# A change to a kernel

A Trainium2 kernel in Tile for eight cores. Each change is traced through the code before it is run; then its result is given, and at the end why.

## The inputs

From the reference program:

~~~python
kernel_name = 'mk_hybrid_d1_jaxref_r4_710573'
~~~

The reference program's inputs, by name, type and shape, before any split over the cores:

~~~text
L0_attn_a_x: bfloat16 [16, 512, 256]
L0_attn_a_in_proj_w: bfloat16 [256, 1024]
L0_attn_a_in_proj_b: bfloat16 [1024]
L0_attn_a_conv_w: bfloat16 [512, 1, 4]
L0_attn_a_conv_b: bfloat16 [512]
L0_attn_a_x_proj_w: bfloat16 [512, 544]
L0_attn_a_x_proj_b: bfloat16 [544]
L0_attn_a_dt_proj_w: bfloat16 [16, 512]
L0_attn_a_dt_proj_b: bfloat16 [512]
L0_attn_a_D: bfloat16 [512]
L0_attn_a_out_proj_w: bfloat16 [512, 256]
L0_attn_a_out_proj_b: bfloat16 [256]
L0_attn_b_w_q: bfloat16 [256, 256]
L0_attn_b_w_k: bfloat16 [256, 256]
L0_attn_b_w_v: bfloat16 [256, 256]
L0_ffn_Wr: bfloat16 [256, 8]
L0_ffn_W1: bfloat16 [8, 256, 1024]
L0_ffn_b1: bfloat16 [8, 1024]
L0_ffn_W2: bfloat16 [8, 1024, 256]
L0_ffn_b2: bfloat16 [8, 256]
~~~

## The kernel

This version passes the check below. Lines that stand in the diff are not repeated here, as marked.

~~~python
import concourse.bass as bass
from concourse import mybir
BF = mybir.dt.bfloat16
F32 = mybir.dt.float32
ALU = mybir.AluOpType
AF = mybir.ActivationFunctionType
AX = mybir.AxisListType
DM, DI, NS, T, NB = 256, 512, 16, 512, 2
E, H, CAP = 8, 1024, 80
EPS = 1e-5
BIG = 30000.0
def input_shard_spec():
    return {"L0_attn_a_x": (("core_a", "core_b", "hbm"), None, None)}
class K:
    turn = 0
    tags, sfx = ["mA", "mB"], "A"
    def __init__(self, tc, ins, out):
        self.tc, self.nc, self.ins, self.out = tc, tc.nc, {k: v[:] for k, v in ins.items()}, out[:]
    def mm(self, out, lhsT, rhs, start=True, stop=True):
        self.nc.tensor.matmul(out, lhsT, rhs, start=start, stop=stop, skip_group_check=True)
    def act(self, out, in_, func, **kw):
        self.nc.scalar.activation(out, in_, func, **kw)
    def ptag(self):
        self.turn += 1
        return self.tags[self.turn % len(self.tags)]
    def ps(self):
        return self.psum.tile([128, 512], F32, name="mm", tag=self.ptag())
    def psb(self):
# ... lines 29 to 39 stand in the diff
        A = "L0_attn_a_"
        ld = nc.sync.dma_start
        self.x_in = []
        for b in range(NB):
            self.x_in.append(self.big.tile([128, 2, 2, DM], BF, name=f"xin{b}"))
        def load_x(b, eng):
            src = ins[A + "x"][b].rearrange("(h p r) c -> p r h c", h=2, p=128, r=2)
# ... lines 47 to 60 stand in the diff
        nc.scalar.dma_start(out=rows[12:16, :], in_=ins[A + "x_proj_b"][32:544].rearrange("(r p) -> r p", p=128))
        nc.scalar.dma_start(out=rows[16:20, :], in_=ins[A + "dt_proj_b"].rearrange("(r p) -> r p", p=128))
        nc.scalar.dma_start(out=rows[20:24, :], in_=ins[A + "D"].rearrange("(r p) -> r p", p=128))
        nc.scalar.dma_start(out=rows[24:25, :], in_=ins[A + "x_proj_b"][0:128].rearrange("(r p) -> r p", p=128))
        load_x(1, nc.sync)
        self.w_xp = c.tile([128, 4, 544], BF, name="w_xp")
        ld(out=self.w_xp[:], in_=ins[A + "x_proj_w"].rearrange("(k p) n -> p k n", p=128))
        self.w_dt = c.tile([128, DI], BF, name="w_dt")
        nc.gpsimd.memset(self.w_dt[:], 0.0)
        ld(out=self.w_dt[0:16, :], in_=ins[A + "dt_proj_w"])
        self.bbp = c.tile([128, NS], BF, name="bbp")
        nc.gpsimd.memset(self.bbp[:], 0.0)
        ld(out=self.bbp[0:1, :], in_=ins[A + "x_proj_b"][16:32].rearrange("(o n) -> o n", o=1))
        self.nhalf = c.tile([128, 4], F32, name="nhalf")
        nc.gpsimd.memset(self.nhalf[:], -0.5)
        self.row0 = self.masked("row0", ALU.not_equal, 0, 0.0, 1.0, [[0, 128]])
        p = self.psb()
# ... lines 78 to 111 stand in the diff
        self.w1 = self.big.tile([128, E, 2, H], BF, name="w1")
        for e in range(E):
            ld(out=self.w1[:, e], in_=ins["L0_ffn_W1"][e].rearrange("(k p) n -> p k n", p=128))
        self.lt = self.masked("lt", ALU.is_ge, 0, 0.0, 1.0, [[-1, 128]])
        self.le = self.masked("le", ALU.is_gt, 0, 0.0, 1.0, [[-1, 128]])
        self.ones = c.tile([128, 128], BF, name="ones")
# ... lines 118 to 128 stand in the diff
                for ck in range(2):
                    nc.tensor.transpose(p[:, dk * 256 + ck * 128 : dk * 256 + ck * 128 + 128], src[:, ck, dk * 128 : dk * 128 + 128], self.ident[:])
            nc.vector.tensor_copy(dst[:], p[:, 0:512].rearrange("p (a b) -> p a b", a=2))
        self.wqk = c.tile([128, 2, DM], BF, name="wqk")
        p = self.ps()
        for ck in range(2):
            for dk in range(2):
                self.mm(p[:, ck * 256 : ck * 256 + 256], wqT[:, dk, ck * 128 : ck * 128 + 128], wkT[:, dk, :], start=(ck == 0 and dk == 0), stop=(dk == 1))
        nc.vector.tensor_copy(self.wqk[:], p[:].rearrange("p (a b) -> p a b", a=2))
    def load_w2(self):
        self.w2 = []
        for e in range(E):
# ... lines 141 to 146 stand in the diff
        mv = pool.tile([128, 4, 2], F32, name="mv", tag="mv" + self.sfx)
        for j in range(4):
            nc.vector.bn_stats(st[:, j, :], x[:, j, :])
            nc.vector.bn_aggr(mv[:, j, :], st[:, j, :])
        rs = pool.tile([128, 4], F32, name="rs", tag="rs" + self.sfx)
        nc.vector.tensor_scalar(rs[:], mv[:, :, 1], EPS, None, ALU.add)
        nc.gpsimd.tensor_tensor(rs[:], rs[:], self.nhalf[:], ALU.pow)
        xn = pool.tile([128, 4, DM], BF, name="xn", tag="xn" + self.sfx, bufs=1)
# ... lines 155 to 161 stand in the diff
                nc.tensor.transpose(p[:, cc * 512 + j * 128 : cc * 512 + j * 128 + 128], xn[:, j, cc * 128 : cc * 128 + 128], self.ident[:])
        xnT = pool.tile([128, 2, T], BF, name="xnT", tag="xnT" + self.sfx, bufs=1)
        nc.vector.tensor_copy(xnT[:], p[:].rearrange("p (a b) -> p a b", a=2))
        return xn, xnT
    def buf(self, b, name, shape, off):
        if b == 0:
            return self.w2p.tile(shape, BF, name=name + "0", offset=off)
        tag = "xcs1" if off == 16384 else name + "1"
        return self.mp.tile(shape, BF, name=name + "1", tag=tag)
    def mamba_a(self, b):
        nc = self.nc
        m = self.mp
        S = self.st[b]
        x = self.x_in[b][:].rearrange("p r h c -> p (r h) c")
        xn, xnT = self.ln(x, self.sp)
# ... lines 177 to 187 stand in the diff
            taps = [[(1, 0), (0, 1), (1, 1), (0, 2)], [(0, 1), (1, 1), (0, 2), (1, 2)]]
            for r in range(2):
# ... lines 190 to 200 stand in the diff
        S = self.st[b]
        xcs = S["xcs"]
        xcf = xcs[:].rearrange("p d r k -> p d (r k)")
        p = self.ps()
        for k in range(4):
            self.mm(p[:], self.w_xp[:, k, 0:128], xcf[:, k, :], start=k == 0, stop=k == 3)
        ds = m.tile([128, T], BF, name="ds", tag="ds")
        nc.vector.tensor_scalar(ds[:], p[:], self.vec[:, 24:25], None, ALU.add)
        p = self.ps()
        for j in range(4):
            for k in range(4):
                self.mm(p[:, j * 16 : j * 16 + 16], xcf[:, k, j * 128 : j * 128 + 128], self.w_xp[:, k, 16:32], start=(j == 0 and k == 0), stop=False)
            self.mm(p[:, j * 16 : j * 16 + 16], self.row0[:], self.bbp[:], start=False)
        Bt = m.tile([128, 4, NS], BF, name="Bt", tag="Bt")
        nc.vector.tensor_copy(Bt[:], p[:, 0:64].rearrange("p (a b) -> p a b", a=4))
        Bs = m.tile([128, 2], F32, name="Bs", tag="Bs")
        nc.vector.tensor_reduce(Bs[:], Bt[:, 0:2, :], AX.X, ALU.add)
        dB = self.buf(b, "dB", [128, 4, NS, 128], 0)
        for j in range(4):
            nc.gpsimd.affine_select(out=dB[:, j], in_=Bt[:, j, :].unsqueeze(2).to_broadcast([128, NS, 128]), pattern=[[0, NS], [-1, 128]], compare_op=ALU.is_equal, fill=0.0, base=0, channel_multiplier=1)
# ... lines 221 to 238 stand in the diff
        vT = m.tile([128, 2, 2, DI], BF, name="vT", tag="vT", bufs=2)
        dT = m.tile([128, 2, DI], BF, name="dT", tag="dT", bufs=2)
        for r in range(3):
            p = self.psb()
            for h in range(2):
                for d in range(4):
                    src = v[:, d, r, h * 128 : h * 128 + 128] if r < 2 else dl[:, d, 1, h * 128 : h * 128 + 128]
                    nc.tensor.transpose(p[:, h * 512 + d * 128 : h * 512 + d * 128 + 128], src, self.ident[:])
            dst = vT[:, r] if r < 2 else dT[:]
            nc.vector.tensor_copy(dst, p[:].rearrange("p (a b) -> p a b", a=2))
        S.update(dB=dB, dS=dS, u=u, dl=dl, vT=vT, dT=dT)
    def mamba_c(self, b):
        nc = self.nc
        m = self.mp
        S = self.st[b]
        x, sz, dB, dS, u, dl, vT, dT = (S[k] for k in ("x", "sz", "dB", "dS", "u", "dl", "vT", "dT"))
        yg = self.buf(b, "yg", [128, 4, T], 16384)
        for dp in range(2):
            ys = []
            lam = m.tile([128, 2, 256], F32, name="lam", tag="lam")
            nc.vector.tensor_tensor(lam[:], dl[:, dp * 2 : dp * 2 + 2, 0, 0:256], dl[:, dp * 2 : dp * 2 + 2, 1, 0:256], ALU.add)
            nc.vector.memset(lam[:, :, 0:1], BIG)
            a1 = m.tile([128, 2, 256], BF, name="a1", tag="a1")
            self.act(a1[:], lam[:], AF.Exp, scale=-1.0)
            for dd in range(2):
                d = dp * 2 + dd
                y = self.psum.tile([128, 2, 256], F32, name="y", tag="y")
                self.mm(y[:].rearrange("p a b -> p (a b)"), self.ddiag[:, d, :], u[:, d, :], start=True, stop=False)
                for h in range(2):
# ... lines 268 to 277 stand in the diff
                nc.gpsimd.tensor_tensor(W[:], ee[:], vbc, ALU.mult)
                for i in range(2):
                    n = np_ * 2 + i
                    if i == 0:
                        self.act(ap[:, :, 0, :], lam[:], AF.Exp, scale=-float(n + 1))
                        nc.gpsimd.tensor_tensor(ap[:, :, 1, :], ap[:, :, 0, :], a1[:], ALU.mult)
                    self.act(ae[:, :, i, :], dl[:, dp * 2 : dp * 2 + 2, 0, 1:257], AF.Exp, scale=-float(n + 1))
                for dd in range(2):
                    d = dp * 2 + dd
                    c = self.psum.tile([128, 2, 256], F32, name="c", tag="c")
                    for h in range(2):
                        self.mm(c[:, :, h * 128 : h * 128 + 128], vT[:, 1, h, d * 128 : d * 128 + 128], dB[:, 2 + h, np_ * 2 : np_ * 2 + 2, :], start=h == 0, stop=False)
# ... lines 290 to 309 stand in the diff
                for d in range(4):
# ... lines 311 to 336 stand in the diff
        p = self.ps()
        first = True
        for r in range(2):
            for h in range(2):
                j = r * 2 + h
                terms = []
                for r2 in range(2):
                    if h == 1:
                        terms.append((self.ones, r2 * 2))
                    terms.append((self.le if r2 < r else self.lt, r2 * 2 + h))
                for i, (msk, j2) in enumerate(terms):
# ... lines 348 to 420 stand in the diff
                j = jp * 2 + jj
# ... lines 422 to 427 stand in the diff
                j = r * 2 + h
                nh = h + 1
                p = self.ps()
                pv = p[:].rearrange("p (r h k) -> p r h k", r=2, h=2)
                for cc in range(2):
# ... lines 433 to 456 stand in the diff
        with self.tc.collective(replica_groups=[list(range(8))], shared_outs=[every[:]], sems=1) as cc:
            (recv,) = cc.sems
            inc = cc.remote_dma_broadcast_einops(every[:], fin[:].rearrange("p a b -> p (a b)"), remote_sem=recv, repeat="R p f -> S p R f")
            cc.wait_inc(recv, inc, acquire=[every[:]])
        dst = self.out.rearrange("(R b) (h p r) c -> b r h p R c", b=NB, h=2, p=128, r=2)
        src = every[:].rearrange("p R (r h c) -> r h p R c", r=2, h=2)
# ... lines 463 to 508 stand in the diff
~~~

## The check

Each version is built for the chip and then run in the instruction-level simulator with its race detector on. The run must end, and the outputs must be finite and agree with the reference within bounds. A version can fail by a data race, a semaphore race, a deadlock, NaN or inf, wrong values, a read of memory that it has not written, or a refusal by the build. The simulator fills memory that was never written with NaN and refuses most reads of bytes that still belong to an earlier tile. Tile gives a tile its slot at its first write; tiles of one tag take their slots in the order in which the code first writes them, while other ready work may be reordered; a deadlock over slots is found when the kernel is built.

## Change 1, to the kernel above

~~~diff
--- before.py
+++ after.py
@@ -29,11 +29,16 @@
         return self.psum.tile([128, 1024], BF, name="mmb", tag=self.ptag())
     def masked(self, name, cmp, base, fill_in, fill, pat, shape=None, cm=1, dt=BF, src=None):
         nc = self.nc
-        t = self.const.tile(shape or [128, 128], dt, name=name)
+        t = src
         if src is None:
+            t = self.last = self.const.tile(shape or [128, 128], dt, name=name)
             nc.gpsimd.memset(t[:], fill_in)
         nc.gpsimd.affine_select(out=t[:], in_=t[:], pattern=pat, compare_op=cmp, fill=fill, base=base, channel_multiplier=cm)
         return t
+    def ft(self, name, shape, off, dt=BF):
+        return self.fp.tile(shape, dt, name=name, offset=off)
+    def st_(self, name, shape, dt=F32):
+        return self.sp.tile(shape, dt, name=name, tag=name + self.sfx, bufs=1)
     def setup(self):
         nc, ins = self.nc, self.ins
         c = self.const
@@ -47,14 +52,14 @@
             for r in range(2):
                 eng.dma_start(out=self.x_in[b][:, r, :, :], in_=src[:, r, :, :])
         load_x(0, nc.sync)
-        rows = self.tmp.tile([128, 128], BF, name="rows")
+        rows = self.ft("rows", [128, 128], 12288)
         nc.gpsimd.memset(rows[:], 0.0)
         self.ident = self.masked("ident", ALU.not_equal, 0, 0.0, 1.0, [[-1, 128]])
-        cw = self.tmp.tile([128, 4, 4], BF, name="cw")
+        cw = self.ft("cw", [128, 4, 4], 12544)
         nc.scalar.dma_start(out=rows[0:8, :], in_=ins[A + "in_proj_b"].rearrange("(r p) -> r p", p=128))
         nc.scalar.dma_start(out=cw[:], in_=ins[A + "conv_w"].rearrange("(d p) o k -> p d (o k)", p=128))
         nc.scalar.dma_start(out=rows[8:12, :], in_=ins[A + "conv_b"].rearrange("(r p) -> r p", p=128))
-        self.w_in = self.tmp.tile([128, 2, 2 * DI], BF, name="w_in")
+        self.w_in = self.ft("w_in", [128, 2, 2 * DI], 0)
         win = ins[A + "in_proj_w"].rearrange("(k p) n -> p k n", p=128)
         ld(out=self.w_in[:, :, 0:512], in_=win[:, :, 0:512])
         ld(out=self.w_in[:, :, 512:1024], in_=win[:, :, 512:1024])
@@ -78,34 +83,43 @@
         nc.tensor.transpose(p[:, 0:128], rows[:], self.ident[:])
         self.vec = c.tile([128, 32], F32, name="vec")
         nc.vector.tensor_copy(self.vec[:], p[:, 0:32])
-        cwf = self.tmp.tile([128, 4, 4], F32, name="cwf")
+        cwf = self.ft("cwf", [128, 4, 4], 12576, F32)
         nc.vector.tensor_copy(cwf[:], cw[:])
-        self.cdiag = self.tmp.tile([128, 4, 4, 128], BF, name="cdiag")
+        self.cdiag = self.ft("cdiag", [128, 4, 4, 128], 4096)
         self.ddiag = c.tile([128, 4, 128], BF, name="ddiag")
+        for d in range(4):
+            nc.gpsimd.tensor_scalar(self.ddiag[:, d, :], self.ident[:], self.vec[:, 20 + d : 21 + d], 0.0, ALU.mult, ALU.add)
         for d in range(4):
             for k in range(4):
                 nc.gpsimd.tensor_scalar(self.cdiag[:, d, k, :], self.ident[:], cwf[:, d, k : k + 1], 0.0, ALU.mult, ALU.add)
+        self.w_out = c.tile([128, 4, DM], BF, name="w_out")
+        ld(out=self.w_out[:], in_=ins[A + "out_proj_w"].rearrange("(k p) n -> p k n", p=128))
+        self.opb = c.tile([128, DM], BF, name="opb")
+        nc.gpsimd.memset(self.opb[:], 0.0)
+        ld(out=self.opb[0:1, :], in_=ins[A + "out_proj_b"].rearrange("(o n) -> o n", o=1))
     def setup2(self):
         nc, ins = self.nc, self.ins
         c = self.const
         A = "L0_attn_a_"
         ld = nc.sync.dma_start
-        for d in range(4):
-            nc.gpsimd.tensor_scalar(self.ddiag[:, d, :], self.ident[:], self.vec[:, 20 + d : 21 + d], 0.0, ALU.mult, ALU.add)
-        self.w_out = c.tile([128, 4, DM], BF, name="w_out")
-        ld(out=self.w_out[:], in_=ins[A + "out_proj_w"].rearrange("(k p) n -> p k n", p=128))
-        self.opb = c.tile([128, DM], BF, name="opb")
-        nc.gpsimd.memset(self.opb[:], 0.0)
-        ld(out=self.opb[0:1, :], in_=ins[A + "out_proj_b"].rearrange("(o n) -> o n", o=1))
         self.w_r = c.tile([128, 2, E], BF, name="w_r")
         ld(out=self.w_r[:], in_=ins["L0_ffn_Wr"].rearrange("(k p) n -> p k n", p=128))
-        self.b1p = c.tile([128, E, 128], BF, name="b1p")
-        nc.gpsimd.memset(self.b1p[:], 0.0)
-        ld(out=self.b1p[0:8, :, :], in_=ins["L0_ffn_b1"].rearrange("e (k p) -> k e p", p=128))
-        self.b2p = c.tile([128, DM], BF, name="b2p")
-        nc.gpsimd.memset(self.b2p[:], 0.0)
-        ld(out=self.b2p[0:8, :], in_=ins["L0_ffn_b2"])
-        self.w_q, self.w_k = [self.tmp.tile([128, 2, DM], BF, name=f"w_{n}") for n in "qk"]
+        rows = self.ft("rowsB", [128, 128], 12800)
+        nc.gpsimd.memset(rows[:], 0.0)
+        ld(out=rows[0:64, :], in_=ins["L0_ffn_b1"].rearrange("e (k p) -> (e k) p", p=128))
+        for cc in range(2):
+            ld(out=rows[64 + 8 * cc : 72 + 8 * cc, :], in_=ins["L0_ffn_b2"][:, cc * 128 : cc * 128 + 128])
+        p = self.psb()
+        nc.tensor.transpose(p[:, 0:128], rows[:], self.ident[:])
+        self.b1 = c.tile([128, E, 8], F32, name="b1")
+        nc.vector.tensor_copy(self.b1[:], p[:, 0:64].rearrange("p (a b) -> p a b", a=E))
+        self.b1h = c.tile([128, E, 8], BF, name="b1h")
+        nc.vector.tensor_copy(self.b1h[:], p[:, 0:64].rearrange("p (a b) -> p a b", a=E))
+        self.nb1 = c.tile([128, E, 8], F32, name="nb1")
+        nc.vector.tensor_scalar(self.nb1[:], self.b1[:], -1.0, None, ALU.mult)
+        self.b2 = c.tile([128, 2, E], F32, name="b2")
+        nc.vector.tensor_copy(self.b2[:], p[:, 64:80].rearrange("p (a b) -> p a b", a=2))
+        self.w_q, self.w_k = [self.ft(f"w_{n}", [128, 2, DM], 8192 + 1024 * i) for i, n in enumerate("qk")]
         self.w_v = c.tile([128, 2, DM], BF, name="w_v")
         for n, t in zip("qkv", (self.w_q, self.w_k, self.w_v)):
             ld(out=t[:], in_=ins[f"L0_attn_b_w_{n}"].rearrange("(k p) n -> p k n", p=128))
@@ -118,11 +132,12 @@
         nc.gpsimd.memset(self.ones[:], 1.0)
         self.negl = self.masked("negl", ALU.is_ge, 0, 0.0, -1e9, [[-1, 128]])
         self.negs = self.masked("negs", ALU.is_gt, 0, 0.0, -1e9, [[-1, 128]])
-        self.ind = self.masked("ind", ALU.not_equal, 0, 0.0, 1.0, [[-1, 8], [0, CAP]], shape=[128, 8, CAP])
+        self.masked("emask", ALU.is_ge, 0, 1.0, 0.0, [[128, 5], [-CAP, E]], shape=[128, 5, E])
+        self.emask = self.masked("emask", ALU.is_ge, CAP - 1, 1.0, 0.0, [[-128, 5], [CAP, E]], shape=[128, 5, E], cm=-1, src=self.last)
         self.iota1 = c.tile([128, CAP], BF, name="iota1")
         nc.gpsimd.iota(self.iota1[:], pattern=[[1, CAP]], base=1, channel_multiplier=0, allow_small_or_imprecise_dtypes=True)
-        wqT = self.tmp.tile([128, 2, DM], BF, name="wqT")
-        wkT = self.tmp.tile([128, 2, DM], BF, name="wkT")
+        wqT = self.ft("wqT", [128, 2, DM], 10240)
+        wkT = self.ft("wkT", [128, 2, DM], 11264)
         for src, dst in ((self.w_q, wqT), (self.w_k, wkT)):
             p = self.psb()
             for dk in range(2):
@@ -141,6 +156,12 @@
             t = self.w2p.tile([128, 8, DM], BF, name=f"w2_{e}", offset=e * 4096)
             self.nc.sync.dma_start(out=t[:], in_=self.ins["L0_ffn_W2"][e].rearrange("(k p) n -> p k n", p=128))
             self.w2.append(t)
+        p = self.ps()
+        for e in range(E):
+            for cc in range(2):
+                for hc in range(4, 8):
+                    self.mm(p[:, cc * 8 + e : cc * 8 + e + 1], self.w2[e][:, hc, cc * 128 : cc * 128 + 128], self.b1h[:, e, hc : hc + 1], start=(e == 0 and cc == 0 and hc == 4), stop=hc == 7)
+        self.nc.vector.tensor_tensor(self.b2[:], self.b2[:], p[:, 0:16].rearrange("p (a b) -> p a b", a=2), ALU.add)
     def ln(self, x, pool):
         nc = self.nc
         st = pool.tile([128, 4, 6], F32, name="st", tag="st" + self.sfx)
@@ -155,7 +176,7 @@
         nm = pool.tile([128, 4], F32, name="nm", tag="nm" + self.sfx)
         nc.vector.scalar_tensor_tensor(nm[:], mv[:, :, 0], -1.0, rs[:], ALU.mult, ALU.mult)
         for j in range(4):
-            nc.gpsimd.tensor_scalar(xn[:, j, :], x[:, j, :], rs[:, j : j + 1], nm[:, j : j + 1], ALU.mult, ALU.add)
+            nc.vector.tensor_scalar(xn[:, j, :], x[:, j, :], rs[:, j : j + 1], nm[:, j : j + 1], ALU.mult, ALU.add)
         p = self.psb()
         for cc in range(2):
             for j in range(4):
@@ -177,11 +198,12 @@
         xcs = self.buf(b, "xcs", [128, 4, 2, 256], 16384)
         sz = self.buf(b, "sz", [128, 4, T], 20480)
         S.update(x=x, xcs=xcs, sz=sz)
+        yield
         for d in range(4):
             p = self.ps()
             for cc in range(2):
                 self.mm(p[:], self.w_in[:, cc, d * 128 : d * 128 + 128], xnT[:, cc, :], start=cc == 0, stop=cc == 1)
-            xp = self.rp.tile([128, 2, 258], BF, name="xp", tag="xp")
+            xp = self.mp.tile([128, 2, 258], BF, name="xp", tag="xp")
             nc.gpsimd.memset(xp[:, :, 0:2], 0.0)
             nc.vector.tensor_scalar(xp[:, :, 2:258], p[:].rearrange("p (a b) -> p a b", a=2), self.vec[:, d : d + 1], None, ALU.add)
             q = self.ps()
@@ -190,11 +212,13 @@
                 for k, (sr, off) in enumerate(taps[r]):
                     self.mm(q[:, r * 256 : r * 256 + 256], self.cdiag[:, d, k, :], xp[:, sr, off : off + 256], start=(r == 0 and k == 0), stop=k == 3)
             self.act(xcs[:, d, :, :], q[:].rearrange("p (a b) -> p a b", a=2), AF.Silu, bias=self.vec[:, 8 + d : 9 + d])
+            yield
         for d in range(4):
             p = self.ps()
             for cc in range(2):
                 self.mm(p[:], self.w_in[:, cc, 512 + d * 128 : 512 + d * 128 + 128], xnT[:, cc, :], start=cc == 0, stop=cc == 1)
             self.act(sz[:, d, :], p[:], AF.Silu, bias=self.vec[:, 4 + d : 5 + d])
+            yield
     def mamba_b(self, b):
         nc = self.nc
         m = self.mp
@@ -221,18 +245,21 @@
         dS = m.tile([128, 2, 128], BF, name="dS", tag="dS", bufs=2)
         for h in range(2):
             nc.vector.tensor_scalar(dS[:, h, :], self.ident[:], Bs[:, h : h + 1], None, ALU.mult)
+        yield
         u = self.buf(b, "u", [128, 4, T], 24576)
         for d in range(4):
             p = self.ps()
             for k in range(4):
                 self.mm(p[:], self.w_xp[:, k, 32 + d * 128 : 32 + d * 128 + 128], xcf[:, k, :], start=k == 0, stop=k == 3)
             self.act(u[:, d, :], p[:], AF.Identity, bias=self.vec[:, 12 + d : 13 + d])
+        yield
         dl = self.buf(b, "dl", [128, 4, 2, 258], 28672)
         nc.gpsimd.memset(dl[:, :, :, 256:258], 0.0)
         for d in range(4):
             p = self.ps()
             self.mm(p[:], self.w_dt[:, d * 128 : d * 128 + 128], ds[:])
             self.act(dl[:, d, :, 0:256], p[:].rearrange("p (a b) -> p a b", a=2), AF.Softplus, bias=self.vec[:, 16 + d : 17 + d])
+        yield
         v = self.buf(b, "v", [128, 4, 2, 256], 16384)
         for d in range(4):
             nc.vector.tensor_tensor(v[:, d], dl[:, d, :, 0:256], u[:, d, :].rearrange("p (a b) -> p a b", a=2), ALU.mult)
@@ -268,10 +295,10 @@
                     self.mm(y[:, 0, h * 128 : h * 128 + 128], vT[:, 0, h, d * 128 : d * 128 + 128], dS[:, h, :], start=False, stop=False)
                 ys.append(y)
             for np_ in range(NS // 2):
-                ap = self.rp.tile([128, 2, 2, 256], BF, name="ap", tag="ap", bufs=3)
-                ae = self.rp.tile([128, 2, 2, 256], BF, name="ae", tag="ae", bufs=3)
-                W = self.rp.tile([128, 2, 2, 256], BF, name="W", tag="W", bufs=3)
-                ee = self.rp.tile([128, 2, 2, 256], BF, name="ee", tag="ee")
+                ap = self.mp.tile([128, 2, 2, 256], BF, name="ap", tag="ap", bufs=3)
+                ae = self.mp.tile([128, 2, 2, 256], BF, name="ae", tag="ae", bufs=3)
+                W = self.mp.tile([128, 2, 2, 256], BF, name="W", tag="W", bufs=3)
+                ee = self.mp.tile([128, 2, 2, 256], BF, name="ee", tag="ee")
                 for i in range(2):
                     self.act(ee[:, i], dT[:, :, dp * 256 : dp * 256 + 256], AF.Exp, scale=-float(np_ * 2 + i + 1))
                 vbc = vT[:, 0, :, dp * 256 : dp * 256 + 256].unsqueeze(1).to_broadcast([128, 2, 2, 256])
@@ -290,20 +317,22 @@
                     for i in range(2):
                         for h in range(2):
                             self.mm(c[:, i, h * 128 : h * 128 + 128], W[:, i, h, dd * 128 : dd * 128 + 128], dB[:, h, np_ * 2 + i, :], start=False, stop=(i == 1 and h == 1))
-                    hh = self.rp.tile([128, 2, 256], BF, name="hh", tag="hh", bufs=3)
+                    hh = self.mp.tile([128, 2, 256], BF, name="hh", tag="hh", bufs=3)
                     nc.vector.tensor_tensor_scan(hh[:].rearrange("p a b -> p (a b)"), ap[:, dd].rearrange("p a b -> p (a b)"), c[:].rearrange("p a b -> p (a b)"), 0.0, ALU.mult, ALU.add)
-                    g = self.rp.tile([128, 2, 256], BF, name="g", tag="g", bufs=3)
+                    g = self.mp.tile([128, 2, 256], BF, name="g", tag="g", bufs=3)
                     nc.vector.tensor_tensor(g[:], ae[:, dd], hh[:], ALU.mult)
                     last = np_ == NS // 2 - 1
                     for i in range(2):
                         self.mm(ys[dd][:, 1, :], self.ident[:], hh[:, i, :], start=False, stop=False)
                         self.mm(ys[dd][:, 0, 1:256], self.ident[:], g[:, i, 0:255], start=False, stop=last and i == 1)
+                yield
             for dd in range(2):
                 d = dp * 2 + dd
                 nc.vector.tensor_tensor(yg[:, d, :], ys[dd][:].rearrange("p a b -> p (a b)"), sz[:, d, :], ALU.mult)
         xr = self.big.tile([128, 4, DM], F32, name=f"xr{b}")
+        S["xr"] = xr
         for jp in range(2):
-            p = self.ps()
+            p = self.psum.tile([128, 512], F32, name="o", tag="c")
             for jj in range(2):
                 j = jp * 2 + jj
                 o = p[:, jj * 256 : jj * 256 + 256]
@@ -311,26 +340,26 @@
                     self.mm(o, yg[:, d, j * 128 : j * 128 + 128], self.w_out[:, d, :], start=(jj == 0 and d == 0), stop=False)
                 self.mm(o, self.row0[:], self.opb[:], start=False)
             nc.vector.tensor_tensor(xr[:, jp * 2 : jp * 2 + 2, :], x[:, jp * 2 : jp * 2 + 2, :], p[:].rearrange("p (a b) -> p a b", a=2), ALU.add)
-        return xr
+        yield
     def moe(self, xr, out=None):
         nc = self.nc
-        s, f = self.sp, self.fp
-        xn, xnT = self.ln(xr, s)
+        xn, xnT = self.ln(xr, self.sp)
+        yield
         p = self.ps()
         for j in range(4):
             for cc in range(2):
                 self.mm(p[:, j * 8 : j * 8 + 8], xnT[:, cc, j * 128 : j * 128 + 128], self.w_r[:, cc, :], start=(j == 0 and cc == 0), stop=cc == 1)
-        lg = s.tile([128, 4, E], F32, name="lg", tag="lg")
+        lg = self.st_("lg", [128, 4, E], F32)
         nc.vector.tensor_copy(lg[:], p[:, 0:32].rearrange("p (a b) -> p a b", a=4))
-        m8 = s.tile([128, 4, 8], F32, name="m8", tag="m8")
+        m8 = self.st_("m8", [128, 4, 8], F32)
         for j in range(4):
             nc.vector.max(m8[:, j, :], lg[:, j, :])
-        sel = s.tile([128, 4, E], BF, name="sel", tag="sel")
+        sel = self.st_("sel", [128, 4, E], BF)
         nc.vector.tensor_tensor(sel[:], lg[:], m8[:, :, 1:2].to_broadcast([128, 4, E]), ALU.is_ge)
-        ex = s.tile([128, 4, E], F32, name="ex", tag="ex")
+        ex = self.st_("ex", [128, 4, E], F32)
         nc.vector.tensor_tensor(ex[:], lg[:], m8[:, :, 0:1].to_broadcast([128, 4, E]), ALU.subtract)
         self.act(ex[:], ex[:], AF.Exp)
-        sm = s.tile([128, 4], F32, name="sm", tag="sm")
+        sm = self.st_("sm", [128, 4], F32)
         nc.vector.tensor_reduce(sm[:], ex[:], AX.X, ALU.add)
         nc.vector.reciprocal(sm[:], sm[:])
         nc.vector.tensor_tensor(ex[:], ex[:], sm[:].unsqueeze(2).to_broadcast([128, 4, E]), ALU.mult)
@@ -348,73 +377,93 @@
                     self.mm(p[:, j * 8 : j * 8 + 8], msk[:], sel[:, j2, :], start=first, stop=i == len(terms) - 1)
                     first = False
         pos = p[:, 0:32].rearrange("p (a b) -> p a b", a=4)
-        kp = s.tile([128, 4, E], F32, name="kp", tag="kp")
+        kp = self.st_("kp", [128, 4, E], F32)
         nc.vector.scalar_tensor_tensor(kp[:], pos, float(CAP), sel[:], ALU.is_lt, ALU.mult)
-        q1 = s.tile([128, 4, E], BF, name="q1", tag="q1")
+        q1 = self.st_("q1", [128, 4, E], BF)
         nc.vector.scalar_tensor_tensor(q1[:], pos, 1.0, kp[:], ALU.add, ALU.mult)
-        pk = s.tile([128, 4, E], BF, name="pk", tag="pk")
+        pk = self.st_("pk", [128, 4, E], BF)
         nc.vector.tensor_tensor(pk[:], ex[:], kp[:], ALU.mult)
-        S = f.tile([128, 4, E, CAP], BF, name="S", tag="S")
+        S = self.ft("S", [128, 4, E, CAP], 2560)
         nc.vector.tensor_tensor(S[:].rearrange("p a b c -> p (a b) c"), self.iota1[:].unsqueeze(1).to_broadcast([128, 32, CAP]), q1[:].rearrange("p a b -> p (a b)").unsqueeze(2).to_broadcast([128, 32, CAP]), ALU.is_equal)
-        bT = f.tile([128, 2, E, CAP], BF, name="bT", tag="bT")
+        yield
+        bT = self.ft("bT", [128, 2, E, CAP], 0)
         for cc in range(2):
             for eh in range(2):
                 p = self.ps()
                 for j in range(4):
                     self.mm(p[:, 0:320], xn[:, j, cc * 128 : cc * 128 + 128], S[:, j, eh * 4 : eh * 4 + 4, :], start=j == 0, stop=j == 3)
                 self.act(bT[:, cc, eh * 4 : eh * 4 + 4, :], p[:, 0:320].rearrange("p (a b) -> p a b", a=4), AF.Copy)
-        p = self.ps()
-        for e in range(E):
+        yield
+        Sf = S[:].rearrange("p j e c -> p j (e c)")
+        p = self.ps()
+        for k in range(5):
             for j in range(4):
-                self.mm(p[0:CAP, e : e + 1], S[:, j, e, :], pk[:, j, e : e + 1], start=(e == 0 and j == 0), stop=j == 3)
-        gt = s.tile([128, E], F32, name="gt", tag="gt")
-        nc.vector.tensor_copy(gt[0:CAP, :], p[0:CAP, 0:E])
-        ST = f.tile([128, E, T], BF, name="ST", tag="ST")
-        for e2 in range(4):
+                self.mm(p[:, k * 8 : k * 8 + 8], Sf[:, j, k * 128 : k * 128 + 128], pk[:, j, :], start=(k == 0 and j == 0), stop=j == 3)
+        gm = self.st_("gm", [128, 5, E])
+        nc.vector.tensor_tensor(gm[:], p[:, 0:40].rearrange("p (a b) -> p a b", a=5), self.emask[:], ALU.mult)
+        gt = self.st_("gt", [128, 5])
+        nc.vector.tensor_reduce(gt[:], gm[:], AX.X, ALU.add)
+        ST = self.ft("ST", [128, 5, T], 7680)
+        for k0 in (0, 2, 4):
+            nk = min(2, 5 - k0)
             p = self.psb()
-            for ee in range(2):
+            for k in range(nk):
                 for j in range(4):
-                    nc.tensor.transpose(p[0:CAP, ee * 512 + j * 128 : ee * 512 + j * 128 + 128], S[:, j, e2 * 2 + ee, :], self.ident[:])
-            nc.vector.tensor_copy(ST[0:CAP, e2 * 2 : e2 * 2 + 2, :], p[0:CAP, :].rearrange("p (a b) -> p a b", a=2))
-        ys = f.tile([128, E, DM], BF, name="ys", tag="S")
-        for e in range(E):
-            hs = self.rp.tile([128, 8, CAP], BF, name="hs", tag="hs")
-            for hf in range(2):
-                p = self.ps()
-                self.mm(p[:, 0:320], self.b1p[:, e, :], self.ind[:, hf * 4 : hf * 4 + 4, :], start=True, stop=False)
-                for hq in range(4):
-                    hc = hf * 4 + hq
-                    for cc in range(2):
-                        self.mm(p[:, hq * 80 : hq * 80 + 80], self.w1[:, e, cc, hc * 128 : hc * 128 + 128], bT[:, cc, e, :], start=False, stop=cc == 1)
-                src = p[:, 0:320].rearrange("p (a b) -> p a b", a=4)
-                if hf == 0:
-                    self.act(hs[:, 0:4, :], src, AF.Relu)
-                else:
-                    nc.vector.tensor_scalar(hs[:, 4:8, :], src, 0.0, None, ALU.max)
-            p = self.ps()
-            self.mm(p[0:CAP, 0:DM], self.ind[:, e, :], self.b2p[:], start=True, stop=False)
-            for hc in range(8):
-                self.mm(p[0:CAP, 0:DM], hs[:, hc, :], self.w2[e][:, hc, :], start=False, stop=hc == 7)
-            self.act(ys[0:CAP, e, :], p[0:CAP, 0:DM], AF.Copy, scale=gt[0:CAP, e : e + 1])
+                    nc.tensor.transpose(p[:, k * 512 + j * 128 : k * 512 + j * 128 + 128], Sf[:, j, (k0 + k) * 128 : (k0 + k) * 128 + 128], self.ident[:])
+            nc.vector.tensor_copy(ST[:, k0 : k0 + nk, :], p[:, 0 : nk * 512].rearrange("p (a b) -> p a b", a=nk))
+        yield
+        ys = self.ft("ys", [128, 5, DM], 2560)
+        yT = self.ft("yT", [128, 2, E, CAP], 5120)
+        yTf = yT[:].rearrange("p a e c -> p a (e c)")
+        for es, ks in (((0, 1, 2), (0,)), ((3, 4, 5), (1, 2)), ((6, 7), (3, 4))):
+            py = self.ps()
+            pyv = py[:, 0 : len(es) * 160].rearrange("p (e a c) -> p e a c", a=2, c=CAP)
+            for ei, e in enumerate(es):
+                hs = self.ft("hs", [128, 8, CAP], 19968 + 1280 * (e % 2))
+                for hf in range(2):
+                    p = self.ps()
+                    for hq in range(4):
+                        hc = hf * 4 + hq
+                        for cc in range(2):
+                            self.mm(p[:, hq * 80 : hq * 80 + 80], self.w1[:, e, cc, hc * 128 : hc * 128 + 128], bT[:, cc, e, :], start=(hq == 0 and cc == 0), stop=cc == 1)
+                    if hf == 0:
+                        for hq in range(4):
+                            self.act(hs[:, hq, :], p[:, hq * 80 : hq * 80 + 80], AF.Relu, bias=self.b1[:, e, hq : hq + 1])
+                    else:
+                        nc.vector.tensor_tensor(hs[:, 4:8, :], p[:, 0:320].rearrange("p (a b) -> p a b", a=4), self.nb1[:, e, 4:8].unsqueeze(2).to_broadcast([128, 4, CAP]), ALU.max)
+                for cc in range(2):
+                    for hc in range(8):
+                        self.mm(pyv[:, ei, cc, :], self.w2[e][:, hc, cc * 128 : cc * 128 + 128], hs[:, hc, :], start=(ei == 0 and cc == 0 and hc == 0), stop=hc == 7)
+                yield
+            ne = len(es)
+            nc.vector.tensor_tensor(yT[:, :, es[0] : es[0] + ne, :].rearrange("p a e c -> p e a c"), pyv, self.b2[:, :, es[0] : es[0] + ne].rearrange("p a e -> p e a").unsqueeze(3).to_broadcast([128, ne, 2, CAP]), ALU.add)
+            p = self.psb()
+            for i, k in enumerate(ks):
+                for cc in range(2):
+                    nc.tensor.transpose(p[:, i * 256 + cc * 128 : i * 256 + cc * 128 + 128], yTf[:, cc, k * 128 : k * 128 + 128], self.ident[:])
+            for i, k in enumerate(ks):
+                self.act(ys[:, k, :], p[:, i * 256 : i * 256 + 256], AF.Copy, scale=gt[:, k : k + 1])
+            yield
         for jp in range(2):
             p = self.ps()
             for jj in range(2):
                 j = jp * 2 + jj
-                for e in range(E):
-                    self.mm(p[:, jj * 256 : jj * 256 + 256], ST[0:CAP, e, j * 128 : j * 128 + 128], ys[0:CAP, e, :], start=(jj == 0 and e == 0), stop=e == 7)
+                for k in range(5):
+                    self.mm(p[:, jj * 256 : jj * 256 + 256], ST[:, k, j * 128 : j * 128 + 128], ys[:, k, :], start=(jj == 0 and k == 0), stop=k == 4)
             dst = xr if out is None else out
             nc.vector.tensor_tensor(dst[:, jp * 2 : jp * 2 + 2, :], xr[:, jp * 2 : jp * 2 + 2, :], p[:].rearrange("p (a b) -> p a b", a=2), ALU.add)
+        yield
     def attn(self, xr):
         nc = self.nc
-        s, f = self.sp, self.fp
-        xn, xnT = self.ln(xr, s)
-        qT = f.tile([128, 2, T], BF, name="qT", tag="bT")
+        xn, xnT = self.ln(xr, self.sp)
+        yield
+        qT = self.ft("qT", [128, 2, T], 0)
         for ck in range(2):
             p = self.ps()
             for cc in range(2):
                 self.mm(p[:], self.wqk[:, cc, ck * 128 : ck * 128 + 128], xnT[:, cc, :], start=cc == 0, stop=cc == 1)
             self.act(qT[:, ck, :], p[:], AF.Copy)
-        vv = f.tile([128, 4, DM], BF, name="vv", tag="S")
+        vv = self.ft("vv", [128, 4, DM], 2560)
         for jp in range(2):
             p = self.ps()
             for jj in range(2):
@@ -422,6 +471,7 @@
                 for cc in range(2):
                     self.mm(p[:, jj * 256 : jj * 256 + 256], xnT[:, cc, j * 128 : j * 128 + 128], self.w_v[:, cc, :], start=(jj == 0 and cc == 0), stop=cc == 1)
             nc.vector.tensor_copy(vv[:, jp * 2 : jp * 2 + 2, :], p[:].rearrange("p (a b) -> p a b", a=2))
+        yield
         kv = xnT[:].rearrange("p a (r h k) -> p a r h k", r=2, h=2)
         for r in range(2):
             for h in range(2):
@@ -433,24 +483,25 @@
                     self.mm(pv[:, :, 0:nh, :], qT[:, cc, j * 128 : j * 128 + 128], kv[:, cc, :, 0:nh, :], start=cc == 0, stop=False)
                 for r2 in range(2):
                     self.mm(pv[:, r2, h, :], self.ident[:], (self.negl if r2 <= r else self.negs)[:], start=False, stop=r2 == 1)
-                mx = s.tile([128, 1], F32, name="mx", tag="mx")
+                mx = self.sp.tile([128, 1], F32, name="mx", tag="mx" + self.sfx)
                 nc.vector.tensor_reduce(mx[:], pv[:, :, 0:nh, :], AX.XYZ, ALU.max)
                 nc.vector.tensor_scalar(mx[:], mx[:], -1.0 / 16.0, None, ALU.mult)
-                pe = f.tile([128, 2, 2, 128], BF, name="pe", tag="pe", bufs=2)
-                sm = s.tile([128, 1], F32, name="asm", tag="asm")
+                pe = self.ft("pe", [128, 2, 2, 128], 15872 + 1024 * (j % 2))
+                sm = self.sp.tile([128, 1], F32, name="asm", tag="asm" + self.sfx)
                 self.act(pe[:, :, 0:nh, :], pv[:, :, 0:nh, :], AF.Exp, scale=1.0 / 16.0, bias=mx[:], accum_out=sm[:])
                 nc.vector.reciprocal(sm[:], sm[:])
                 pt = self.psb()
                 blocks = [(r2, h2) for r2 in range(2) for h2 in range(nh)]
                 for i, (r2, h2) in enumerate(blocks):
                     nc.tensor.transpose(pt[:, i * 128 : i * 128 + 128], pe[:, r2, h2, :], self.ident[:])
-                pT = f.tile([128, 4, 128], BF, name="pT", tag="pT", bufs=2)
+                pT = self.ft("pT", [128, 4, 128], 17920 + 1024 * (j % 2))
                 n = len(blocks)
                 nc.vector.tensor_copy(pT[:, 0:n, :], pt[:, 0 : n * 128].rearrange("p (a b) -> p a b", a=n))
                 o = self.ps()
                 for i, (r2, h2) in enumerate(blocks):
                     self.mm(o[:, 0:DM], pT[:, i, :], vv[:, r2 * 2 + h2, :], start=i == 0, stop=i == n - 1)
                 nc.vector.scalar_tensor_tensor(xr[:, j, :], o[:, 0:DM], sm[:], xr[:, j, :], ALU.mult, ALU.add)
+                yield
     def gather(self, b, fin):
         nc = self.nc
         every = self.gp.tile([128, 8, 4 * DM], BF, name=f"every{b}", tag="every")
@@ -463,46 +514,65 @@
         for r in range(2):
             for h in range(2):
                 (nc.sync if r else nc.scalar).dma_start(out=dst[b, r, h], in_=src[r, h])
+    def rest(self, b):
+        xr = self.st[b]["xr"]
+        yield from self.moe(xr)
+        yield from self.attn(xr)
+        fin = self.sp.tile([128, 4, DM], BF, name=f"fin{b}", bufs=1)
+        yield from self.moe(xr, out=fin)
+        self.st[b]["fin"] = fin
+    def step(self, strm, n=1):
+        gen, self.tags, self.sfx, pool = strm
+        if pool is not None:
+            self.fp = pool
+        for _ in range(n):
+            try:
+                next(gen)
+            except StopIteration:
+                return False
+        return True
+    def drain(self, strm):
+        while self.step(strm):
+            pass
     def run(self):
         tc = self.tc
         self.st = [{}, {}]
-        ALLT = ["mA", "mB", "c", "y"]
+        ALLT, LO, HI = ["mA", "mB", "c", "y"], ["mA", "mB"], ["c", "y"]
         with (
             tc.sbuf_pool(name="const", bufs=1) as self.const,
             tc.sbuf_pool(name="big", bufs=1) as self.big,
             tc.sbuf_pool(name="sp", bufs=2) as self.sp,
-            tc.sbuf_pool(name="rp", bufs=2) as self.rp,
             tc.sbuf_pool(name="w2p", bufs=1) as self.w2p,
+            tc.sbuf_pool(name="fp", bufs=1) as fp,
             tc.psum_pool(name="psum", bufs=2) as self.psum,
         ):
+            self.fp = fp
             with tc.sbuf_pool(name="mp", bufs=1) as self.mp:
-                with tc.sbuf_pool(name="tmp", bufs=1) as self.tmp:
-                    self.tags, self.sfx = ALLT, "A"
-                    self.setup()
-                    self.mamba_a(0)
-                    self.mamba_a(1)
-                    self.mamba_b(0)
-                    self.tags = ["mA"]
-                    self.setup2()
-                with tc.sbuf_pool(name="fp", bufs=1, reuse_waits="tile") as self.fp:
-                    xr = [self.mamba_c(0)]
-                    self.load_w2()
-                    self.mamba_b(1)
-                    fin = []
-                    self.tags, self.sfx = ["mB"], "B"
-                    self.moe(xr[0])
-                    self.attn(xr[0])
-                    fin.append(self.sp.tile([128, 4, DM], BF, name="fin", tag="fin", bufs=1))
-                    self.moe(xr[0], out=fin[0])
-                    self.tags, self.sfx = ["mA"], "A"
-                    xr.append(self.mamba_c(1))
-            with tc.sbuf_pool(name="fp2", bufs=1, reuse_waits="tile") as self.fp, tc.sbuf_pool(name="gp", bufs=1, reuse_waits="tile") as self.gp:
-                    self.gather(0, fin[0])
-                    self.tags, self.sfx = ALLT, "B"
-                    self.moe(xr[1])
-                    self.attn(xr[1])
-                    fin.append(self.sp.tile([128, 4, DM], BF, name="fin", tag="fin", bufs=1))
-                    self.moe(xr[1], out=fin[1])
-                    self.gather(1, fin[1])
+                self.tags, self.sfx = ALLT, "A"
+                self.setup()
+                self.drain((self.mamba_a(0), ALLT, "A", fp))
+                self.drain((self.mamba_b(0), ALLT, "A", fp))
+                self.drain((self.mamba_a(1), LO, "B", fp))
+                c0 = (self.mamba_c(0), HI, "A", fp)
+                self.step(c0, 4)
+                self.tags = LO
+                self.setup2()
+                b1 = (self.mamba_b(1), LO, "B", fp)
+                while self.step(c0, 2):
+                    self.step(b1)
+                self.drain(b1)
+                self.tags = LO
+                self.load_w2()
+                c1 = (self.mamba_c(1), HI, "A", fp)
+                r0 = (self.rest(0), LO, "B", fp)
+                while self.step(c1):
+                    self.step(r0)
+            with tc.sbuf_pool(name="fp2", bufs=1, reuse_waits="tile") as fp2, tc.sbuf_pool(name="gp", bufs=2, reuse_waits="tile") as self.gp:
+                r1 = (self.rest(1), HI, "A", fp2)
+                while self.step(r0):
+                    self.step(r1)
+                self.gather(0, self.st[0]["fin"])
+                self.drain((r1[0], ALLT, "A", fp2))
+                self.gather(1, self.st[1]["fin"])
 def kernel(tc, ins, outs):
     K(tc, ins, outs[0]).run()
~~~

### Trace

1. Inventory, in diff order.
 - `masked`: takes an existing tile through `src`, and records `self.last`. `ft` places `fp` tiles at byte offsets; `st_` makes one-slot `sp` tags per suffix.
 - `setup`: rows, cw, w_in, cwf, cdiag move from `tmp` to `fp`; ddiag, w_out, opb move up from `setup2`.
 - `setup2`: b1p, b2p, ind give way to b1, b1h, nb1, b2 by one transpose; `emask` is new.
 - `load_w2`: adds a W2ᵀ·b1 sum into b2.
 - `ln`: xn moves from gpsimd to vector.
 - `mamba_a/b/c`, `moe`, `attn`: become generators; `rp` tiles move to `mp`; "o" takes tag "c".
 - `moe`: slots are packed as 5×128 rather than 8×80; y is produced transposed.
 - `run`: interleaves streams on tags LO and HI; gives gp two slots.

2. `fp` byte map. Setup: w_in 0–4096, cdiag 4096–8192, w_q/w_k 8192–10240, wqT/wkT 10240–12288, rows 12288–12544, cw to 12576, cwf to 12640, rowsB 12800–13056. `moe`: bT 0–2560, S 2560–7680, ST 7680–12800, ys 2560–5120, yT 5120–7680, hs 19968–22528. `attn`: qT 0–2048, vv 2560–4608, pe 15872–17920, pT 17920–19968. Do two live tiles overlap? ys and yT lie on S, whose last readers are the gate matmuls and the transposes into ST, both coded earlier. S lies on w_in and cdiag, last read in `mamba_a(1)`, drained before r0 exists. No live pair overlaps. Overlaid offsets in a plain pool occur already in `w2p` (w2 over dB), so Tile orders them through tile releases.

3. Emask. The first call keeps 1.0 where p+128k−80e ≥ 0; the second, with `cm=-1` and base 79, where 79−p−128k+80e ≥ 0. For k=0, p=100: e=0 gives −21 and is cleared; e=1 gives 20 and 59 and stays. For k=4, p=127 (slot 639): e=7 gives 79 and 0, kept. Each row keeps exactly its own expert. `src=self.last` is the tile made just before, already filled by its memset.

4. Biases. rowsB row e*8+k holds b1[e, 128k..], so column e*8+k after the transpose is `b1[:, e, k]`. Rows 64+8cc+e give `b2[:, cc, e]`. The memset covers rows 80–127. For hc 4..7, `ALU.max` against nb1 gives max(x,−b) = relu(x+b)−b, so W2ᵀb over hc 4..7 is owed, and `for hc in range(4, 8)` adds exactly that into b2. hc 0..3 use Relu with the bias. Is b2 finished before use? `load_w2` follows `setup2` and precedes r0's first step.

5. PSUM flags. In `load_w2` only e=0, cc=0, hc=4 starts; later columns find their bits clear, overwrite, then add. This is the Trainium skill's PSUM idiom of one start per bank with disjoint columns. py starts only at ei=0, cc=0, hc=0, and its columns reach 3*160=480 of 512. p for hs starts at hq=0, cc=0. The four Relu reads share a bank with matmuls, but they are inside one tile and Tile serialises same-bank pairs.

6. Packing. Group (0,1,2) fills yT columns 0–239 and transposes k=0 (0–127). Group (3,4,5) fills to 479 and takes k=1,2 (to 383). Group (6,7) fills to 639 and takes k=3,4. Every transposed column is already written. The last matmul pairs ST[:, k] (slots × tokens) with ys[:, k] (slots × channels), K=128, all partitions written: ST by copies of 2, 2 and 1 blocks. An empty slot has gate 0 and finite y.

7. Operands. yT's add reads PSUM once, and b2 from SBUF, in three free dims (ne, 2, 80). The hs max has one PSUM input. The gm product likewise. Gpsimd takes no PSUM operand in the new lines. `gt` is fp32, so its reduce is not low precision. The Copy scale and Relu bias are [128,1] fp32. xn on vector uses rs and nm, both fp32.

8. Can py wedge its tag? It is held over three experts while `self.ps()` runs six times. With LO, say py draws mB; the p tiles go mA, mB, mA, mB, mA, mB. First writes on mB are p(e0), then py, then p(e1), p(e2). py holds one bank; p(e0) is released by the max before py can complete, so p(e1) has that bank, then p(e2). Slots come from a free pool, so a held slot does not block the other. A strict rotation would give p(e2) py's slot and wedge, but the free-pool rule closes this. The shared `turn` may send several p tiles to py's tag when r0 and r1 alternate; one bank remains for them still.

9. Streams and tags. Four tags of two slots make eight banks. c0 and c1 use y and c directly; b1, `setup2`, `load_w2` and r0 use mA and mB. r1 takes HI only after c1 is exhausted. Suffix B is r0's, and r1's A starts after c1, which calls no `ln`; `mamba_a(1)` under B has been drained. One-slot xn and xnT are thus never wanted by two live streams.

10. Run loops. c0 yields 8 per dp, 16, plus a final one: 17. After 4, six double steps reach 16; the seventh takes the final yield and then ends, returning False. So xr0 is recorded before r0. b1 has at least three yields, is stepped six times and then drained; a finished generator only returns False. v's tag "xcs1" follows xcs's last read, as b1's own order gives. c1 finishes in 17 steps; r0 needs 16 per `moe` and 6 in `attn`, 38, so it outlives `mp` but touches only fp, sp and the outer pools. `step` restores `self.fp` for each stream. fin is recorded before r0's StopIteration, hence before `gather(0, ...)`.

11. ddiag, w_out, opb: c0 starts before `setup2`, and all three are now written in `setup`. vec precedes ddiag. row0 precedes too. b1h and `w_r` are needed only by later code.

12. Gather. gp with two slots gives every1 its own 16384 bytes; fp2 plus gp is 22528+32768=55296, against mp's roughly 78000 (dB1 16384, ap/ae/W 18432, vT 8192 and the rest). In the mp phase rp's roughly 33300 become about 27700, fp grows by 2560, fin1 adds 2048, and const loses about 3000: no growth. The collective's own lines are unchanged and come in the same order on every core.

13. Weighing. No fault was followed to a failure. The riskiest new access is py's bank held across expert yields, closed by slots being taken from the free pool once p(e0) is read. Next is ys and yT over S, closed by ST's transposes coming earlier in code. A smaller doubt is repeated names at different offsets such as hs, where the printed lines show no conflict. The forecast is that the version will pass.

Verdict before the run: it passes the check (chance of passing: 80 in 100).

### Result

The version passed the check.

## Why change 1 passed

A near version read memory that it had not written, or went out of bounds:

~~~text
concourse.bass_interp.WorkerFailure: Worker process crashed during simulation: 1 (exit code 1), 2 (exit code 1), 3 (exit code 1), 4 (exit code 1), 5 (exit code 1), 6 (exit code 1), 7 (exit code 1), 8 (exit code 1)
Worker 1 raised RuntimeError: Attempt to read data for sbuf tensor ddiag_161 (id: 20) accessed memory that's uninitialized
(The other workers' errors are in this exception's `raised`, and on stderr.)
~~~

From that version to this one:

~~~diff
--- before.py
+++ after.py
@@ -89,6 +89,13 @@
         self.ddiag = c.tile([128, 4, 128], BF, name="ddiag")
         for d in range(4):
+            nc.gpsimd.tensor_scalar(self.ddiag[:, d, :], self.ident[:], self.vec[:, 20 + d : 21 + d], 0.0, ALU.mult, ALU.add)
+        for d in range(4):
             for k in range(4):
                 nc.gpsimd.tensor_scalar(self.cdiag[:, d, k, :], self.ident[:], cwf[:, d, k : k + 1], 0.0, ALU.mult, ALU.add)
+        self.w_out = c.tile([128, 4, DM], BF, name="w_out")
+        ld(out=self.w_out[:], in_=ins[A + "out_proj_w"].rearrange("(k p) n -> p k n", p=128))
+        self.opb = c.tile([128, DM], BF, name="opb")
+        nc.gpsimd.memset(self.opb[:], 0.0)
+        ld(out=self.opb[0:1, :], in_=ins[A + "out_proj_b"].rearrange("(o n) -> o n", o=1))
     def setup2(self):
         nc, ins = self.nc, self.ins
@@ -96,11 +103,4 @@
         A = "L0_attn_a_"
         ld = nc.sync.dma_start
-        for d in range(4):
-            nc.gpsimd.tensor_scalar(self.ddiag[:, d, :], self.ident[:], self.vec[:, 20 + d : 21 + d], 0.0, ALU.mult, ALU.add)
-        self.w_out = c.tile([128, 4, DM], BF, name="w_out")
-        ld(out=self.w_out[:], in_=ins[A + "out_proj_w"].rearrange("(k p) n -> p k n", p=128))
-        self.opb = c.tile([128, DM], BF, name="opb")
-        nc.gpsimd.memset(self.opb[:], 0.0)
-        ld(out=self.opb[0:1, :], in_=ins[A + "out_proj_b"].rearrange("(o n) -> o n", o=1))
         self.w_r = c.tile([128, 2, E], BF, name="w_r")
         ld(out=self.w_r[:], in_=ins["L0_ffn_Wr"].rearrange("(k p) n -> p k n", p=128))
~~~

The change starts `mamba_c(0)` before `setup2`: `self.step(c0, 4)` stands ahead of `self.setup2()`. The generator's first stretch, before any yield, runs `self.mm(y[:].rearrange("p a b -> p (a b)"), self.ddiag[:, d, :], u[:, d, :], start=True, stop=False)` for d = 0 and 1. So ddiag must be written by then. What keeps it right is the loop that now sits in `setup`, `nc.gpsimd.tensor_scalar(self.ddiag[:, d, :], self.ident[:], ...)`, after vec is filled.

The near version differs only in that block. It left the loop in `setup2`, while the tile itself was already allocated in `setup`. The name therefore resolved, but the traced matmul came before the traced write. The message names exactly that tensor: "ddiag_161 ... accessed memory that's uninitialized". The rule comes from the message and the code: Tile's dependency tracking can order a read after a write only if the write is traced first.

The same move carries w_out and opb, which are first read after the sixteen scan yields. In the near version `setup2` had already run by then, so by the code only ddiag was exposed. In the kernel before the change, `self.setup2()` preceded `xr = [self.mamba_c(0)]`, which protected ddiag there.

On a chip. No chip run of this version is shown, and a pass in the simulator leaves that open.

The trace in hindsight. The forecast was right. Step 11 decided it: "c0 starts before `setup2`, and all three are now written in `setup`"; the near version confirms it for ddiag. Step 13 ranked py's held bank as the riskiest access instead, though the proven one is ddiag. Step 1 is wrong on one tile: it says that "`rp` tiles move to `mp`", but hs went from `rp` to `fp`, where step 2 places it. The recount gives 17 yields in `mamba_c`, 16 per `moe`, 6 in `attn`, 38 in `rest`; the emask values and the `fp` map also hold. The pass settles for the build the doubts of step 8 (py's slot, which leant on the free-pool rule) and step 12 (space, where the tiles in the printed lines and the diff do add up to the "roughly 78000"), and for the simulator the reuse of `fp` bytes in step 2.

To carry over. When a function becomes a generator and its first steps move ahead of a setup call, list every constant those first steps read and check that its write, not only its `tile()` call, is traced earlier.
